# A change to a kernel

A Trainium2 kernel in Tile. Each change is traced through the code before it is run; then its result is given, and at the end why.

## The inputs

The reference program's inputs, by name, type and shape:

~~~text
L0_attn_x_seq: float32 [4, 1024, 128]
L0_attn_Wq: float32 [128, 128]
L0_attn_bq: float32 [128]
L0_attn_Wk: float32 [128, 128]
L0_attn_bk: float32 [128]
L0_attn_Wv: float32 [128, 128]
L0_attn_bv: float32 [128]
L0_attn_gamma: float32 []
L0_ffn_w_router: float32 [8, 128]
L0_ffn_w1: float32 [8, 128, 176]
L0_ffn_w2: float32 [8, 176, 128]
L0_ffn_w3: float32 [8, 128, 176]
L0_c: float32 [4, 128]
L0_wmod: float32 [128, 768]
L1_attn_Wq: float32 [4, 128, 128]
L1_attn_bq: float32 [4, 128]
L1_attn_Wk: float32 [4, 128, 128]
L1_attn_bk: float32 [4, 128]
L1_attn_Wv: float32 [4, 128, 128]
L1_attn_bv: float32 [4, 128]
L1_attn_Wo: float32 [4, 128, 128]
L1_attn_bo: float32 [4, 128]
L1_attn_W1: float32 [4, 128, 512]
L1_attn_b1: float32 [4, 512]
L1_attn_W2: float32 [4, 512, 128]
L1_attn_b2: float32 [4, 128]
L1_attn_g1: float32 [4, 128]
L1_attn_be1: float32 [4, 128]
L1_attn_g2: float32 [4, 128]
L1_attn_be2: float32 [4, 128]
L1_attn_gf: float32 [128]
L1_attn_bef: float32 [128]
L1_ffn_Wr: float32 [128, 8]
L1_ffn_br: float32 [8]
L1_ffn_W1: float32 [8, 128, 256]
L1_ffn_b1: float32 [8, 256]
L1_ffn_W2: float32 [8, 256, 128]
L1_ffn_b2: float32 [8, 128]
L1_c: float32 [4, 128]
L1_wmod: float32 [128, 768]
L2_attn_W_write: float32 [128, 128]
L2_attn_W_read: float32 [128, 128]
L2_attn_W_beta: float32 [1, 128]
L2_attn_decay: float32 [1]
L2_ffn_Wr: float32 [128, 8]
L2_ffn_br: float32 [8]
L2_ffn_W1: float32 [8, 128, 512]
L2_ffn_b1: float32 [8, 512]
L2_ffn_W2: float32 [8, 512, 128]
L2_ffn_b2: float32 [8, 128]
L2_c: float32 [4, 128]
L2_wmod: float32 [128, 768]
L3_attn_Wq: float32 [128, 128]
L3_attn_bq: float32 [128]
L3_attn_Wk: float32 [128, 128]
L3_attn_bk: float32 [128]
L3_attn_Wv: float32 [128, 128]
L3_attn_bv: float32 [128]
L3_attn_Wa: float32 [1, 128]
L3_attn_ba: float32 [1]
L3_attn_Wb: float32 [1, 128]
L3_attn_bb: float32 [1]
L3_attn_Wg: float32 [128, 128]
L3_attn_bg: float32 [128]
L3_attn_Wo: float32 [128, 128]
L3_attn_bo: float32 [128]
L3_ffn_Wp1: float32 [128, 128]
L3_ffn_bp1: float32 [128]
L3_ffn_Wp2: float32 [128, 8]
L3_ffn_bp2: float32 [8]
L3_ffn_W1: float32 [8, 128, 256]
L3_ffn_b1: float32 [8, 256]
L3_ffn_W2: float32 [8, 256, 128]
L3_ffn_b2: float32 [8, 128]
L3_ffn_Wo: float32 [128, 128]
L3_ffn_bo: float32 [128]
L3_c: float32 [4, 128]
L3_wmod: float32 [128, 768]
~~~

## The kernel

This version passes the check below. Parts that the changes do not touch are left out, as marked.

~~~python
from contextlib import ExitStack
import numpy as np
import concourse.bass as bass
import concourse.tile as tile
from concourse import mybir
from concourse._compat import with_exitstack
F32 = mybir.dt.float32
I32 = mybir.dt.int32
AF = mybir.ActivationFunctionType
ALU = mybir.AluOpType
AX = mybir.AxisListType
P = 128
B = 4
T = 1024
NS = T // P
NT = B * T
NC = NT // 512
NTL = NT // P
E = 8
L0H = 176
L0J = E * L0H // P
L1L = 4
BIG = 3.0e38
def _layout(spec):
    at, n = {}, 0
    for name, width in spec:
        at[name] = (n, n + width)
        n += width
    return at, n
_CONST, _CONST_N = _layout(
    [("ident", P), ("mu", P), ("sl", P), ("lvl", 7 * P), ("e_ji", P), ("e_ij", P), ("row1", P),
     ("n128", 1), ("p1", 1), ("pidx", 1), ("iota8", E), ("rank8", E),
     ("hm", 4), ("hsel", 16), ("bm", P), ("vm", 4 * P)]
)
_COLS_SPEC = [(f"c{i}", B) for i in range(4)] + [("l0_bq", 1), ("l0_bk", 1)]
# ... lines 36 to 40 left out
_COLS, _COLS_N = _layout(_COLS_SPEC)
_ROWS, _ROWS_N = _layout(
# ... lines 43 to 59 left out
def _constants():
    i = np.arange(P)
    out = np.zeros((P, _CONST_N), np.float32)
    def put(name, a):
        lo, hi = _CONST[name]
        out[:, lo:hi] = np.asarray(a, np.float32).reshape(P, hi - lo)
    row, col = i[:, None], i[None, :]
    put("ident", row == col)
    put("mu", row <= col)
    put("sl", col < row)
    lvl = []
    for k in range(7):
        s = 1 << k
        lvl.append((row // (2 * s) == col // (2 * s)) & ((row // s) % 2 == 1) & ((col // s) % 2 == 0))
    put("lvl", np.stack(lvl, 1))
    put("e_ji", np.maximum(col - row, 0))
# ... lines 76 to 88 left out
    def __init__(self, kind, tile_):
        self.kind, self.t, self.free_at = kind, tile_, 0.0
class Flow:
    LATENCY = 0.12
    TABLE = 1.3
    SLACK = 0.1
    def __init__(self):
        self.clock = dict.fromkeys(("PE", "DVE", "ACT", "POOL", "SP"), 0.0)
        self.free, self.marks, self.table = {}, {}, None
    def stock(self, kind, tiles):
        self.free[kind] = [Buf(kind, t) for t in tiles]
    def give(self, *bufs):
        for b in bufs:
            b.free_at = self.at
            self.free[b.kind].append(b)
    def mark(self, key, later=0.0):
        self.marks[key] = self.at + later
    def _start(self, chain):
        want = chain["want"]
        if want is None:
            return chain["t"]
        what, arg = want
        if what in ("rank", "spawn"):
            return chain["t"]
        if what == "run":
            table, arg = arg
            late = self.TABLE if table and table != self.table else 0.0
            return min(max(self.clock[e], chain["t"]) for e in arg) + late
        if what == "wait":
            return max(chain["t"], self.marks[arg]) if arg in self.marks else None
        kind, n = arg
        have = self.free[kind]
# ... lines 121 to 123 left out
    def run(self, chains):
        live = [{"gen": g, "t": 0.0, "want": None, "rank": 0.0, "no": i} for i, g in enumerate(chains)]
        while live:
            ready, asked = [], set()
            for c in sorted(live, key=lambda c: (c["rank"], c["no"])):
                if c["want"] is not None and c["want"][0] == "take":
                    kind = c["want"][1][0]
                    if kind in asked:
                        continue
                    asked.add(kind)
                s = self._start(c)
                if s is not None:
                    ready.append((s, c))
            assert ready, [c["want"] for c in live]
            first = min(s for s, _ in ready)
            at, c = next((s, c) for s, c in ready if s <= first + self.SLACK)
            got = None
            if c["want"] is None or c["want"][0] == "rank":
                self.at = c["t"]
            elif c["want"][0] == "spawn":
                self.at = c["t"]
                live.append({"gen": c["want"][1], "t": c["t"], "want": None, "rank": c["rank"], "no": c["no"]})
            elif c["want"][0] == "run":
                end = c["t"]
                table, costs = c["want"][1]
                if table and table != self.table:
                    self.table = table
                    self.clock["ACT"] += self.TABLE
                for e, cost in costs.items():
                    self.clock[e] = max(self.clock[e], c["t"]) + cost
                    end = max(end, self.clock[e])
                c["t"] = self.at = end + self.LATENCY
            elif c["want"][0] == "wait":
                c["t"] = self.at = at
            else:
                kind, n = c["want"][1]
                self.free[kind].sort(key=lambda b: b.free_at)
                got = [self.free[kind].pop(0) for _ in range(n)]
                c["t"] = self.at = at
            try:
                c["want"] = c["gen"].send(got)
                if c["want"][0] == "rank":
                    c["rank"] = c["want"][1]
            except StopIteration:
                live.remove(c)
def run(table=None, **engines):
    return ("run", (table, engines))
def take(kind, n=1):
    return ("take", (kind, n))
def one(kind):
    (b,) = yield take(kind)
    return b
def rank(r):
    return ("rank", r)
def spawn(chain):
    return ("spawn", chain)
def wait(key):
    return ("wait", key)
def mm_len(n, m=P):
    return max(n, m) * 0.00167 + 0.01
def dve_len(n):
    return 0.16 + 0.00104 * n
def act_len(n):
    return 0.25 + 0.00083 * n
def pool_len(n):
    return 0.2 + 0.0021 * n
TR_LEN = 0.11
@with_exitstack
def adaln_stack_kernel(ctx: ExitStack, tc: tile.TileContext, a):
    nc = tc.nc
    V, S, G, PE = nc.vector, nc.scalar, nc.gpsimd, nc.tensor
    cp = ctx.enter_context(tc.tile_pool(name="const", bufs=1))
    dram = ctx.enter_context(tc.tile_pool(name="dram", bufs=1, space=bass.MemoryType.DRAM))
    lnp = ctx.enter_context(tc.tile_pool(name="norm", bufs=2))
    sm = ctx.enter_context(tc.tile_pool(name="small", bufs=2))
    psp = ctx.enter_context(tc.tile_pool(name="psum", bufs=6, space=bass.MemoryType.PSUM))
    acp = ctx.enter_context(tc.tile_pool(name="pacc", bufs=2, space=bass.MemoryType.PSUM))
    uid = [0]
    wk = None
    def new(pool, shape, tag, dt=F32, **kw):
        uid[0] += 1
        return pool.tile(shape, dt, tag=tag, name=f"{tag}_{uid[0]}", **kw)
    def work(tag, shape=(P, 512), **kw):
        return new(wk, list(shape), tag, **kw)
    def norm_tile(tag):
        return new(lnp, [P, 512], tag)
    def once(tag, shape, **kw):
        return new(wk, list(shape), tag, bufs=1, **kw)
    def small(tag, shape):
        return new(sm, list(shape), tag)
    def ps(shape=(P, 512)):
        t = new(psp, [P, 512], "ps")
        n = int(np.prod(shape[1:]))
        v = t[: shape[0], :n]
        if len(shape) == 3:
            v = v.rearrange("p (a b) -> p a b", a=shape[1])
        return v
    def acc():
        return new(acp, [P, 512], "acc")
    def mm(out, lhsT, rhs, start=True, stop=True):
        PE.matmul(out, lhsT, rhs, start=start, stop=stop)
    def rep(ap, n):
        return ap.unsqueeze(1).to_broadcast([ap.shape[0], n, ap.shape[1]])
    def spread(ap, n):
        return ap.unsqueeze(2).to_broadcast([ap.shape[0], ap.shape[1], n])
    def v4(t):
        return t.rearrange("p (a b) -> p a b", b=P)
    x = cp.tile([P, NT], F32, name="x")
    h = cp.tile([P, NT], F32, name="h")
    cst = cp.tile([P, _CONST_N], F32, name="cst")
    cols = cp.tile([P, _COLS_N], F32, name="cols")
    rows = cp.tile([P, _ROWS_N], F32, name="rows")
# ... lines 236 to 238 left out
    def K(name):
        lo, hi = _CONST[name]
        return cst[:, lo:hi]
    def C(name, k=0):
        lo, _ = _COLS[name]
        return cols[:, lo + k : lo + k + 1]
    def R(name):
        lo, hi = _ROWS[name]
        return rows[:, lo:hi]
    ident, mu, sl = K("ident"), K("mu"), K("sl")
    ones = cp.tile([P, P], F32, name="ones")
    V.memset(ones, 1.0)
    mean_w = cp.tile([P, P], F32, name="mean_w")
    V.memset(mean_w, 1.0 / P)
    eps5 = cp.tile([P, 1], F32, name="eps5")
    V.memset(eps5, 1e-5)
    mhalf = cp.tile([P, 4], F32, name="mhalf")
    G.memset(mhalf, -0.5)
    def steps(t):
        return t.rearrange("p (b n i) -> p b n i", b=B, n=NS)
    x4, h4 = steps(x), steps(h)
    def chunk(t, c):
        return t[:, c * 512 : (c + 1) * 512]
# ... lines 262 to 264 left out
    def load_weights(i, pool):
        n = (_W0["w2"][1], _W1_N, _W2_N, _W3_N)[i]
        t = new(pool, [P, n], f"w{i}", bufs=1)
        for lo in range(0, n, 2048):
            hi = min(lo + 2048, n)
            nc.sync.dma_start(t[:, lo:hi], a[f"w{i}"][:, lo:hi])
        wts[i] = t
    def W(i, name, k=None, width=P):
        lo, hi = (_W0, _W1, _W2, _W3)[i][name]
        return wts[i][:, lo:hi] if k is None else wts[i][:, lo + k * width : lo + (k + 1) * width]
    late = ExitStack()
    late.__enter__()
    wp1 = late.enter_context(tc.tile_pool(name="weights1", bufs=1))
    early = ExitStack()
    early.__enter__()
    wp0 = early.enter_context(tc.tile_pool(name="weights0", bufs=1))
    load_weights(0, wp0)
    mods = []
    with tc.tile_pool(name="modp", bufs=2) as mp:
        for i in range(4):
# ... lines 285 to 292 left out
            md = cp.tile([P, 6, B], F32, name=f"mod{i}")
# ... lines 294 to 296 left out
            for k in (2, 5):
# ... lines 298 to 304 left out
                V.tensor_tensor(md[:, k, :], ng, sg, ALU.mult)
            mods.append(md)
    load_weights(1, wp1)
    load_weights(2, cp)
    load_weights(3, cp)
    def bcast(col4, tiles=4):
        out = ps((P, tiles, P))
        for t in range(tiles):
            mm(out[:, t, :], col4[:, t : t + 1].to_broadcast([P, P]), ident)
        return out
    def colsum(sq, weight):
        out = ps((P, 4))
        for t in range(4):
            mm(out[:, t : t + 1], sq[:, t, :], weight[:, 0:1])
        return out
    def layernorm(src, dst, affine):
# ... lines 321 to 328 left out
        S.activation(sd, var, AF.Sqrt, bias=eps5)
# ... lines 330 to 334 left out
        if len(affine) == 1:
            S.activation(dst, v4(xn), AF.Identity, scale=affine[0][0], bias=affine[0][1])
        else:
            for t in range(4):
                S.activation(
                    dst[:, t, :], xn[:, t * P : (t + 1) * P], AF.Identity, scale=affine[t][0], bias=affine[t][1]
                )
    def mod_col(i, k, b):
        return mods[i][:, k, b : b + 1]
    def ln_step(i, n):
        layernorm(x4[:, :, n, :], h4[:, :, n, :], [(mod_col(i, 1, b), mod_col(i, 0, b)) for b in range(B)])
    def ln_chunk(i, c):
        b = c // 2
        layernorm(v4(chunk(x, c)), v4(chunk(h, c)), [(mod_col(i, 4, b), mod_col(i, 3, b))])
    def add_gated_step(i, n, val):
        for b in range(B):
            V.scalar_tensor_tensor(x4[:, b, n, :], val[:, b, :], mod_col(i, 2, b), x4[:, b, n, :], ALU.mult, ALU.add)
    def add_gated_chunk(i, c, val):
        V.scalar_tensor_tensor(chunk(x, c), val, mod_col(i, 5, c // 2), chunk(x, c), ALU.mult, ALU.add)
    def gather(idx, table, width, tag):
# ... lines 355 to 359 left out
        for b in range(B):
# ... lines 361 to 363 left out
            )
            out.append(w)
        return out
    def flow():
        return Flow()
    def banks():
        return [ps() for _ in range(6)] + [acc() for _ in range(2)]
    def stock(fl, kind, n, shape=(P, B, P), dt=F32):
        fl.stock(kind, [new(wk, list(shape), f"{kind}{i}", bufs=1, dt=dt) for i in range(n)])
    def norm_stock(fl, n):
        fl.stock("xt", [v4(norm_tile(("ln_xc", "ln_sq", "ln_xn")[i % 3])) for i in range(n)])
        for kind, shape in (("st", (P, 4, 6)), ("mv", (P, 4, 2)), ("ve", (P, 4)), ("rs", (P, 4))):
            stock(fl, kind, 2, shape)
    def flat(t):
        return t.rearrange("p a b -> p (a b)")
    def norm(fl, src, dst, affine):
# ... lines 380 to 382 left out
        yield run(PE=4 * TR_LEN)
# ... lines 384 to 386 left out
        yield run(ACT=act_len(512))
        S.copy(xt, p)
        fl.give(pb)
        st, mv = (yield from one("st")), (yield from one("mv"))
        ve, rs = (yield from one("ve")), (yield from one("rs"))
        yield run(DVE=4 * dve_len(P) + 5 * 0.16)
# ... lines 393 to 397 left out
        yield run(POOL=1.0)
        G.tensor_tensor(rs.t, ve.t, mhalf, ALU.pow)
        yield run(DVE=4 * dve_len(P))
# ... lines 401 to 407 left out
        yield run(PE=4 * TR_LEN)
# ... lines 409 to 411 left out
        if len(affine) == 1:
            yield run(ACT=act_len(512) + 0.1)
            S.activation(dst, p, AF.Identity, scale=affine[0][0], bias=affine[0][1])
        else:
            yield run(ACT=4 * act_len(P) + 0.4)
            for t in range(4):
                S.activation(dst[:, t, :], p[:, t, :], AF.Identity, scale=affine[t][0], bias=affine[t][1])
        fl.give(pb)
    def first_max(v, m, oh, r):
        n = v.shape[1]
        V.tensor_reduce(m, v, AX.X, ALU.max)
        V.tensor_tensor(oh, v, spread(m, E), ALU.is_equal)
        V.tensor_tensor(oh, oh, rep(K("rank8"), n), ALU.mult)
        V.tensor_reduce(r, oh, AX.X, ALU.max)
        V.tensor_tensor(oh, oh, spread(r, E), ALU.is_equal)
    def route_stock(fl):
        stock(fl, "rt", 2, (P, 4, B * E))
        stock(fl, "rm", 2, (P, 3, B))
        stock(fl, "gt", 2, (E, 512))
        fl.stock("gd", [dram.tile([E, 512], F32, name=f"gd{uid[0]}_{i}") for i in range(3)])
        uid[0] += 1
    def normalise(p, s):
        V.tensor_reduce(s, p, AX.X, ALU.add)
        V.reciprocal(s, s)
        V.tensor_tensor(p, p, spread(s, E), ALU.mult)
    def route(fl, n, wr, bias):
# ... lines 438 to 442 left out
        yield run(PE=4 * mm_len(E))
        for b in range(B):
            mm(lg[:, b, :], h4[:, b, n, :], wr)
        yield run(DVE=0.5)
        if bias is not None:
            V.tensor_tensor(p, lg, rep(bias, B), ALU.add)
            lg = p
        V.tensor_reduce(m, lg, AX.X, ALU.max)
        V.tensor_tensor(p if bias is None else rest, lg, spread(m, E), ALU.subtract)
        fl.give(pb)
        if bias is None:
            yield run("exp", ACT=0.3)
            S.activation(p, p, AF.Exp)
# ... lines 456 to 462 left out
            V.tensor_tensor(p, p, oh1, ALU.mult)
        else:
            ex = yield from one("ex")
            yield run("exp", ACT=0.3)
# ... lines 467 to 477 left out
        yield run(PE=4 * TR_LEN)
# ... lines 479 to 481 left out
        yield run(ACT=act_len(512))
        S.copy(gt.t, pb.t[:E, :])
        fl.give(pb)
        yield run(SP=0.2)
# ... lines 486 to 488 left out
    def l0():
# ... lines 490 to 509 left out
        V.tensor_copy(dw, pw[:, P - 1 : P])
        V.tensor_tensor(pw[:, :P], pw[:, :P], mu, ALU.mult)
        dec, grow, g128 = pw[:, :P], pw[:, P : 2 * P], pw[:, 2 * P :]
        fl = flow()
        psum = banks()
        fl.stock("ps", psum[:7])
        fl.stock("po", psum[7:])
        norm_stock(fl, 3)
        route_stock(fl)
        fl.stock("o", [v4(norm_tile(tag)) for tag in ("ln_xc", "ln_sq", "ln_xn")])
        for kind, n in (("q", 2), ("k", 1), ("kd", 2), ("at", 2), ("qs", 2)):
            stock(fl, kind, n)
        stock(fl, "va", 2, (P, B, P + 1))
# ... lines 523 to 529 left out
        def affine(k):
            return [(mod_col(0, k + 1, b), mod_col(0, k, b)) for b in range(B)]
        def prep(w):
            for n in range(w, NS, 2):
                yield rank(n - 2)
                yield from norm(fl, x4[:, :, n, :], h4[:, :, n, :], affine(0))
                yield from prep_step(n)
        def prep_step(n):
# ... lines 538 to 546 left out
            va, kd = (yield from one("va")), (yield from one("kd"))
            pv, pk = yield take("ps", 2)
            yield run(PE=4 * mm_len(P) + 4 * TR_LEN)
            for b in range(B):
# ... lines 551 to 553 left out
            yield run(DVE=dve_len(512), ACT=act_len(512))
            V.tensor_tensor(va.t[:, :, :P], v4(pv.t), rep(R("l0_bv"), B), ALU.add)
            S.activation(kd.t, v4(pk.t), AF.Copy, scale=dw)
            fl.give(pv, pk)
            at = yield from one("at")
            pb = yield from one("ps")
            yield run(PE=4 * mm_len(P))
            for b in range(B):
                mm(v4(pb.t)[:, b, :], kb.t[:, b, :], qb.t[:, b, :])
            yield run(DVE=dve_len(512))
            V.tensor_tensor(at.t, v4(pb.t), rep(dec, B), ALU.mult)
            fl.give(pb, kb)
            qs = None
            if n:
                qs = yield from one("qs")
                yield run(POOL=pool_len(512))
                G.tensor_tensor(qs.t, qb.t, rep(grow, B), ALU.mult)
            fl.give(qb)
            ready[n] = va, kd, at, qs
            fl.mark(("prep", n))
        def halves_of(pbs):
            return [pb.t[:, : 2 * (P + 1)].rearrange("p (a b) -> p a b", a=2) for pb in pbs]
        def state():
            for n in range(NS - 1):
                yield rank(n - 2)
                yield wait(("prep", n))
                va, kd, _, _ = ready[n]
                s = yield from one("s")
                pbs = yield take("ps", 2)
                yield run(PE=4 * mm_len(P + 1))
                for b in range(B):
                    mm(halves_of(pbs)[b // 2][:, b % 2, :], kd.t[:, b, :], va.t[:, b, :])
                yield run(DVE=2 * dve_len(2 * P + 2))
                for i, p in enumerate(halves_of(pbs)):
                    b2 = slice(2 * i, 2 * i + 2)
                    if n:
                        V.scalar_tensor_tensor(s.t[:, b2, :], states[n - 1].t[:, b2, :], g128, p, ALU.mult, ALU.add)
                    else:
                        V.tensor_copy(s.t[:, b2, :], p)
                fl.give(*pbs)
                states[n] = s
                fl.mark(("s", n))
        def attn():
            for n in range(NS):
                yield rank(n - 1)
                yield wait(("prep", n))
                va, kd, at, qs = ready.pop(n)
                if n:
                    yield wait(("s", n - 1))
                s = states[n - 1]
                o = yield from one("o")
                pbs = yield take("ps", 2)
                yield run(PE=(8 if n else 4) * mm_len(P + 1))
                for b in range(B):
                    p = halves_of(pbs)[b // 2][:, b % 2, :]
                    mm(p, at.t[:, b, :], va.t[:, b, :], True, n == 0)
                    if n:
                        mm(p, qs.t[:, b, :], s.t[:, b, :], False, True)
                rds = yield take("rd", 2)
                yield run(DVE=0.7)
                for rd, p in zip(rds, halves_of(pbs)):
                    V.tensor_scalar(rd.t, p[:, :, P], 1e-6, None, ALU.add)
                    V.reciprocal(rd.t, rd.t)
                yield run(ACT=4 * act_len(P))
                for b in range(B):
                    p = halves_of(pbs)[b // 2][:, b % 2, :P]
                    S.activation(o.t[:, b, :], p, AF.Copy, scale=rds[b // 2].t[:, b % 2 : b % 2 + 1])
                fl.give(*pbs, *rds, at)
                if n:
                    fl.give(qs)
                if n < NS - 1:
                    yield wait(("s", n))
                fl.give(va, kd)
                if n:
                    fl.give(s)
                pb = yield from one("ps")
                yield run(PE=4 * TR_LEN)
                for b in range(B):
                    PE.transpose(v4(pb.t)[:, b, :], o.t[:, b, :], ident)
                fl.give(o)
                yield run(DVE=4 * dve_len(P))
                add_gated_step(0, n, v4(pb.t))
                fl.give(pb)
                fl.mark(("x", n))
        def router():
            for n in range(NS):
                yield rank(n)
                yield wait(("x", n))
                yield from norm(fl, x4[:, :, n, :], h4[:, :, n, :], affine(3))
                gt, gd = yield from route(fl, n, W(0, "wr"), None)
                fl.give(gt)
                routed[n] = gd
                fl.mark(("routed", n))
        def gate_loads():
            for n in range(NS):
                yield rank(n)
                yield wait(("gates", n))
                yield wait(("routed", n))
                gd = routed.pop(n)
                for j in range(L0J):
                    g = yield from one("gate")
                    lo = j * P
                    cuts = [lo] + [e * L0H for e in range(E + 1) if lo < e * L0H < lo + P] + [lo + P]
                    yield run(SP=0.2 * len(cuts))
                    for c0, c1 in zip(cuts, cuts[1:]):
                        e = c0 // L0H
                        nc.sync.dma_start(g.t[c0 - lo : c1 - lo, :], gd.t[e, :].partition_broadcast(c1 - c0))
                    gates[n, j] = g
                    fl.mark(("gate", n, j), 3.0)
                fl.give(gd)
        def experts(w, ways):
            for i in range(w, NS * L0J, ways):
                n, j = divmod(i, L0J)
                yield rank(n + 4 + j / L0J)
                yield wait(("gate", n, j))
                hn = h4[:, :, n, :]
                u = yield from one("fu")
                pa, pb = yield take("ps", 2)
                yield run(PE=2 * mm_len(512))
                mm(v4(pa.t), W(0, "w1", j), hn)
                mm(v4(pb.t), W(0, "w3", j), hn)
                yield run("silu", ACT=act_len(512))
                S.activation(u.t, pa.t, AF.Silu)
                yield run(DVE=dve_len(512))
                V.tensor_tensor(u.t, u.t, pb.t, ALU.mult)
                fl.give(pa, pb)
                g = gates.pop((n, j))
                yield run(POOL=pool_len(512))
                G.tensor_tensor(u.t, u.t, g.t, ALU.mult)
                fl.give(g)
                if n not in pos:
                    pos[n] = None
                    pos[n] = [(yield from one("po")), 0]
                    fl.mark(("po", n))
                yield wait(("po", n))
                yield run(PE=mm_len(512))
                po, k = pos[n]
                mm(po.t, W(0, "w2", j), u.t, k == 0, k == L0J - 1)
                pos[n][1] += 1
                fl.give(u)
                if k == L0J - 1:
                    yield run(DVE=4 * dve_len(P))
                    for b in range(B):
                        V.scalar_tensor_tensor(
                            x4[:, b, n, :], v4(po.t)[:, b, :], mod_col(0, 5, b), x4[:, b, n, :], ALU.mult, ALU.add
                        )
                    fl.give(po)
        fl.run([state(), attn(), prep(0), prep(1), router(), gate_loads()] + [experts(w, 4) for w in range(4)])
    def l1_attn():
        y4 = h4
        fl = flow()
        for kind, n in (("q", 3), ("k", 3), ("kt", 2), ("v", 2), ("rb", 2), ("fe", 2), ("tmp", 2), ("rde", 1),
                        ("at", 8), ("y1", 2), ("fu", 3)):
            stock(fl, kind, n)
        psum = banks()
        fl.stock("ps", psum[:3])
        fl.stock("acc", psum[3:4])
        fl.stock("sp", psum[4:])
        norm_stock(fl, 3)
        fl.stock("z", [v4(norm_tile(tag)) for tag in ("ln_xc", "ln_sq", "ln_xn")])
        stock(fl, "qx", 2, (P, 4, B, P))
        stock(fl, "vz", 2, (P, B, 544))
        stock(fl, "rd", 2, (P, B, 16))
        for b in fl.free["vz"]:
            G.memset(b.t, 0.0)
        kv, ks = once("kv", (P, B, P)), once("ks", (P, B))
        ahead, behind = -3, 1
        def first():
            for n in range(NS):
                yield rank(n + ahead)
                yield from norm(fl, x4[:, :, n, :], y4[:, :, n, :], [(mod_col(1, 1, b), mod_col(1, 0, b)) for b in range(B)])
                fl.mark(("y", 0, n))
        def prep(which):
            for l in range(L1L):
                for n in range(which, NS, 2):
                    yield rank(l * NS + n + ahead)
                    yield wait(("y", l, n))
                    yield from prep_step(l, n)
        def prep_step(l, n):
            yn = y4[:, :, n, :]
            qb, kb = (yield from one("q")), (yield from one("k"))
            es = yield take("fe", 2)
            for e, o, nm in zip(es, (qb, kb), "qk"):
                pb = yield from one("ps")
                yield run(PE=mm_len(512))
                mm(v4(pb.t), W(1, "w" + nm, l), yn)
                yield run(DVE=dve_len(512), ACT=act_len(512))
                V.tensor_scalar(flat(e.t), pb.t, C(f"l1_b{nm}{l}"), 0.0, ALU.add, ALU.min)
                S.activation(flat(o.t), pb.t, AF.Relu, bias=C(f"l1_b{nm}{l}"))
                fl.give(pb)
            vb = yield from one("v")
            vp = yield from one("ps")
            yield run(PE=4 * mm_len(P))
            for b in range(B):
                mm(v4(vp.t)[:, b, :], y4[:, b, n, :], W(1, "wv", l))
            yield run("exp", ACT=2 * act_len(512))
            for e in es:
                S.activation(e.t, e.t, AF.Exp)
            yield run(POOL=2 * pool_len(512))
            for e, o in zip(es, (qb, kb)):
                G.tensor_tensor(o.t, o.t, e.t, ALU.add)
            fl.give(*es)
            q, k = qb.t, kb.t
            lo = _ROWS["l1_bv"][0] + l * P
            yield run(DVE=dve_len(512))
            V.tensor_tensor(vb.t, v4(vp.t), rep(rows[:, lo : lo + P], B), ALU.add)
            fl.give(vp)
            kt = yield from one("kt")
            kp = yield from one("ps")
            yield run(PE=4 * TR_LEN)
            for b in range(B):
                PE.transpose(v4(kp.t)[:, b, :], k[:, b, :], ident)
            yield run(ACT=act_len(512))
            S.copy(kt.t, v4(kp.t))
            fl.give(kp)
            if n or l:
                yield wait(("ks", l, n - 1) if n else ("ks", l - 1, NS - 1))
            qc = yield from one("tmp")
            cb = yield from one("ps")
            cum = v4(cb.t)
            yield run(PE=4 * mm_len(P))
            for b in range(B):
                mm(cum[:, b, :], kt.t[:, b, :], mu)
            if n:
                yield run(DVE=4 * dve_len(P) + 0.15)
                for b in range(B):
                    V.scalar_tensor_tensor(
                        qc.t[:, b, :], cum[:, b, :], ks[:, b : b + 1], q[:, b, :], ALU.add, ALU.mult
                    )
                V.tensor_tensor(ks, ks, cum[:, :, P - 1], ALU.add)
            else:
                yield run(DVE=dve_len(512) + 0.15)
                V.tensor_tensor(qc.t, cum, q, ALU.mult)
                V.tensor_copy(ks, cum[:, :, P - 1])
            fl.mark(("ks", l, n))
            fl.give(cb)
            rd = yield from one("rd")
            db = yield from one("ps")
            den = db.t[:, : B * 16].rearrange("p (a b) -> p a b", a=B)
            yield run(PE=4 * mm_len(16))
            for b in range(B):
                mm(den[:, b, :], qc.t[:, b, :], K("hsel"))
            fl.give(qc)
            yield run(DVE=0.8)
            V.tensor_scalar(rd.t, den, 1e-6, None, ALU.add)
            V.reciprocal(rd.t, rd.t)
            fl.give(db)
            rde = yield from one("rde")
            yield run(POOL=0.6)
            G.tensor_copy(rde.t.rearrange("p b (h e) -> p (b h) e", e=8), spread(rd.t.rearrange("p b h -> p (b h)"), 8))
            fl.give(rd)
            rb = yield from one("rb")
            rp = yield from one("ps")
            yield run(PE=4 * TR_LEN)
            for b in range(B):
                PE.transpose(v4(rp.t)[:, b, :], rde.t[:, b, :], ident)
            fl.give(rde)
            yield run(ACT=act_len(512))
            S.copy(rb.t, v4(rp.t))
            fl.give(rp)
            qx, vz = (yield from one("qx")), (yield from one("vz"))
            yield run(ACT=4 * act_len(512), POOL=4 * 0.45)
            for s in range(4):
                S.activation(qx.t[:, s, :, :], q, AF.Copy, scale=K("hm")[:, s : s + 1])
            for b in range(B):
                to = vz.t[:, b, :].rearrange("p (j r) -> p j r", r=136)[:, :, :P]
                G.tensor_copy(
                    to.rearrange("p j (g s) -> p j g s", s=32)[:, :, :, :8],
                    vb.t[:, b, :].rearrange("p (g j e) -> p j g e", g=4, j=4),
                )
            ready[l, n] = (qb, kb, kt, vb, rb, qx, vz)
            fl.mark(("prep", l, n))
        ready = {}
        ats, nums = {}, {}
        every = [(l, n) for l in range(L1L) for n in range(NS)]
        def scores():
            for l, n in every:
                yield rank(l * NS + n)
                yield wait(("prep", l, n))
                k, qx = ready[l, n][1].t, ready[l, n][5].t
                for b in range(B):
                    sps = yield take("sp", 4)
                    yield run(PE=mm_len(512) + 0.2)
                    for d in (2, 3, 1, 0):
                        g = slice(32 * d, 32 * d + 32)
                        mm(v4(sps[d].t), k[g, b, :], qx[g, :, b, :])
                    ats[l, n, b] = [sps, None, None]
                    fl.mark(("scores", l, n, b))
        def mask_dve():
            for l, n in every:
                yield rank(l * NS + n)
                for b in range(B):
                    yield wait(("scores", l, n, b))
                    sps = ats[l, n, b][0]
                    at3 = yield take("at", 3)
                    yield run(DVE=3 * dve_len(512))
                    for d in range(3):
                        V.tensor_tensor(at3[d].t, v4(sps[d].t), rep(mu, 4), ALU.mult)
                    fl.give(*sps[:3])
                    ats[l, n, b][1] = at3
                    fl.mark(("dve", l, n, b))
        def mask_act():
            for l, n in every:
                yield rank(l * NS + n)
                for b in range(B):
                    yield wait(("scores", l, n, b))
                    sp = ats[l, n, b][0][3]
                    a = yield from one("at")
                    yield run(ACT=act_len(512))
                    S.copy(a.t, v4(sp.t))
                    fl.give(sp)
                    yield run(POOL=pool_len(512))
                    G.tensor_tensor(a.t, a.t, rep(mu, 4), ALU.mult)
                    ats[l, n, b][2] = a
                    fl.mark(("act", l, n, b))
        def state():
            for l, n in every:
                yield rank(l * NS + n)
                yield wait(("prep", l, n))
                _, _, kt, vb, _, _, _ = ready[l, n]
                if n < NS - 1:
                    if n:
                        t = yield from one("tmp")
                    kp = yield from one("ps")
                    yield run(PE=4 * mm_len(P))
                    for b in range(B):
                        mm(v4(kp.t)[:, b, :], kt.t[:, b, :], vb.t[:, b, :])
                    if n:
                        yield run(DVE=dve_len(512))
                        V.tensor_tensor(t.t, v4(kp.t), rep(K("bm"), B), ALU.mult)
                        fl.give(kp)
                        yield wait(("inter", l, n))
                        yield run(POOL=pool_len(512))
                        G.tensor_tensor(kv, kv, t.t, ALU.add)
                        fl.give(t)
                    else:
                        if l:
                            yield wait(("inter", l - 1, NS - 1))
                        yield run(DVE=dve_len(512))
                        V.tensor_tensor(kv, v4(kp.t), rep(K("bm"), B), ALU.mult)
                        fl.give(kp)
                fl.give(kt, vb)
                fl.mark(("kv", l, n))
        def values():
            for l, n in every:
                yield rank(l * NS + n)
                nb = yield from one("acc")
                num = v4(nb.t)
                yield wait(("prep", l, n))
                if n:
                    yield wait(("kv", l, n - 1))
                    q = ready[l, n][0].t
                    yield run(PE=4 * mm_len(P))
                    for b in range(B):
                        PE.matmul(
                            num[:, b, :], kv[:, b, :], q[:, b, :], start=b == 0, stop=False, skip_group_check=True
                        )
                    fl.mark(("inter", l, n))
                for b in range(B):
                    yield wait(("dve", l, n, b))
                    yield wait(("act", l, n, b))
                    _, at3, a = ats.pop((l, n, b))
                    at4 = at3 + [a]
                    vz = ready[l, n][6].t
                    yield run(PE=4 * mm_len(P) + 0.3)
                    for s in range(4):
                        for d in (3, 2, 1, 0):
                            g = slice(32 * d, 32 * d + 32)
                            PE.matmul(
                                num[g, b, :], vz[:, b, s * P + 32 * d : s * P + 32 * d + 32], at4[d].t[:, s, :],
                                start=n == 0 and s == 0 and b == 0, stop=s == 3, skip_group_check=True,
                            )
                    fl.give(*at4)
                nums[l, n] = nb
                fl.mark(("num", l, n))
        def attn_out():
            for l, n in every:
                yield rank(l * NS + n)
                yield wait(("num", l, n))
                nb = nums.pop((l, n))
                qb, kb, kt, vb, rb, qx, vz = ready.pop((l, n))
                at = yield from one("tmp")
                yield run(DVE=dve_len(512))
                V.tensor_tensor(at.t, v4(nb.t), rb.t, ALU.mult)
                fl.give(nb, qb, kb, rb, qx, vz)
                z = yield from one("z")
                pb = yield from one("ps")
                yield run(PE=mm_len(512))
                mm(v4(pb.t), W(1, "wo", l), at.t)
                fl.give(at)
                yield run(DVE=dve_len(512))
                V.scalar_tensor_tensor(z.t, v4(pb.t), C(f"l1_bo{l}"), y4[:, :, n, :], ALU.add, ALU.add)
                fl.give(pb)
                ready["z", l, n] = z
                fl.mark(("z", l, n))
        def tail(which):
            for l in range(L1L):
                for n in range(which, NS, 2):
                    yield rank(l * NS + n + behind)
                    yield wait(("z", l, n))
                    yield from tail_step(l, n, ready.pop(("z", l, n)))
        def tail_step(l, n, z):
            y1 = yield from one("y1")
            yield from norm(fl, z.t, y1.t, [(C(f"l1_g1{l}"), C(f"l1_be1{l}"))])
            fl.give(z)
            po = yield from one("ps")
            for f in range(4):
                u = yield from one("fu")
                pb = yield from one("ps")
                yield run(PE=mm_len(512))
                mm(pb.t, W(1, "w1", 4 * l + f), flat(y1.t))
                yield run("gelu", ACT=act_len(512))
                S.activation(flat(u.t), pb.t, AF.Gelu, bias=C(f"l1_b1{l}", f))
                fl.give(pb)
                yield run(PE=mm_len(512))
                mm(po.t, W(1, "w2", 4 * l + f), flat(u.t), f == 0, f == 3)
                fl.give(u)
            yield run(DVE=dve_len(512))
            V.scalar_tensor_tensor(flat(y1.t), po.t, C(f"l1_b2{l}"), flat(y1.t), ALU.add, ALU.add)
            fl.give(po)
            yn = y4[:, :, n, :]
            yield from norm(fl, y1.t, yn, [(C(f"l1_g2{l}"), C(f"l1_be2{l}"))])
            fl.give(y1)
            fl.mark(("y", l + 1, n))
            if l == L1L - 1:
                o = yield from one("y1")
                yield from norm(fl, yn, o.t, [(C("l1_gf"), C("l1_bef"))])
                yield run(DVE=4 * dve_len(P))
                add_gated_step(1, n, o.t)
                fl.give(o)
        chains = [attn_out(), state(), values(), mask_dve(), mask_act(), scores()]
        fl.run(chains + [tail(0), tail(1), prep(0), prep(1), first()])
    def l1_ffn():
        fl = flow()
        psum = banks()
        fl.stock("ps", psum[:6])
        fl.stock("po", psum[6:])
        norm_stock(fl, 3)
        route_stock(fl)
        stock(fl, "ex", 2, (P, B, E))
        stock(fl, "fu", 6, (P, 512))
        stock(fl, "gate", 12, (P, 512))
        routed, gates, pos = {}, {}, {}
        def router():
            for n in range(NS):
                yield rank(n - 1)
# ... lines 1000 to 1009 left out
        def gate_loads():
            for n in range(NS):
                yield rank(n)
                yield wait(("gates", n))
                yield wait(("routed", n))
                gd = routed.pop(n)
                for e in range(E):
                    g = yield from one("gate")
# ... lines 1018 to 1022 left out
        def experts(w, ways):
            for i in range(w, NS * E, ways):
# ... lines 1025 to 1027 left out
                hn = h4[:, :, n, :]
                g = gates.pop((n, e))
                us = yield take("fu", 2)
                for j, u in enumerate(us):
                    pa = yield from one("ps")
# ... lines 1033 to 1055 left out
    def tri_inverse(fl, key, cl, w):
        lvl, lv = K("lvl"), {}
        def masks():
            for k in range(7):
                b = yield from one(f"lv{w}")
                yield run(POOL=pool_len(512))
                G.tensor_tensor(b.t, cl.t, rep(lvl[:, k * P : (k + 1) * P], B), ALU.mult)
                lv[k] = b
                fl.mark((key, k))
            fl.give(cl)
# ... lines 1066 to 1069 left out
        yield run(PE=4 * TR_LEN)
        for b in range(B):
            PE.transpose(v4(pb.t)[:, b, :], lv[0].t[:, b, :], ident)
        yield run(DVE=dve_len(512))
        V.tensor_tensor(ub.t, rep(ident, B), v4(pb.t), ALU.subtract)
        fl.give(lv[0], pb)
        for k in range(1, 7):
            yield wait((key, k))
            tb, db = (yield from one("iT")), (yield from one("iD"))
            pd, pt = yield take("ps", 2)
            yield run(PE=4 * mm_len(P) + 4 * TR_LEN)
            for b in range(B):
# ... lines 1082 to 1084 left out
            yield run(ACT=2 * act_len(512))
            S.copy(db.t, v4(pd.t))
            S.copy(tb.t, v4(pt.t))
            fl.give(pd, pt, lv[k])
            nb = yield from one("iU")
# ... lines 1090 to 1098 left out
    def log_sigmoid(out, v, tag):
        n = v.shape[1]
        t = small(tag + "t", (P, n))
        V.tensor_scalar(t, v, -1.0, None, ALU.mult)
        V.tensor_tensor(t, t, v, ALU.min)
        S.activation(t, t, AF.Exp)
        S.activation(t, t, AF.Ln, bias=ones[:, 0:1])
        V.scalar_tensor_tensor(out, v, 0.0, t, ALU.min, ALU.subtract)
    def delta_stock(fl, ways):
        fl.stock("ps", banks())
        norm_stock(fl, 3)
        for kind, n in (("iU", 2 * ways + 1), ("iT", ways), ("iD", ways), ("cl", ways)):
            stock(fl, kind, n)
        for w in range(ways):
            stock(fl, f"lv{w}", 2)
        stock(fl, "rn", ways, (P, 4))
        stock(fl, "ns", 2, (P, 4))
    def unit_keys(fl, src, kt, kf):
        pb = yield from one("ps")
        yield run(PE=4 * TR_LEN)
        for b in range(B):
            PE.transpose(v4(pb.t)[:, b, :], src[:, b, :], ident)
        yield run(ACT=act_len(512))
        S.copy(kt, v4(pb.t))
        fl.give(pb)
        st, mv = (yield from one("st")), (yield from one("mv"))
        ns, rn = (yield from one("ns")), (yield from one("rn"))
        yield run(DVE=4 * dve_len(P) + 7 * 0.16)
# ... lines 1127 to 1133 left out
        yield run(POOL=1.0)
        G.tensor_tensor(rn.t, ns.t, mhalf, ALU.pow)
        yield run(DVE=4 * dve_len(P))
# ... lines 1137 to 1140 left out
        yield run(PE=4 * TR_LEN)
        for b in range(B):
            PE.transpose(v4(pb.t)[:, b, :], kt[:, b, :], ident)
        yield run(ACT=act_len(512))
        S.copy(kf, v4(pb.t))
        fl.give(pb)
    def add_gated(fl, i, n, val):
        yield run(DVE=4 * dve_len(P))
        add_gated_step(i, n, val)
    def norms(fl, i, early, w):
        for n in range(w, NS, 2):
            yield rank(n - early)
            affine = [(mod_col(i, 1, b), mod_col(i, 0, b)) for b in range(B)]
            yield from norm(fl, x4[:, :, n, :], h4[:, :, n, :], affine)
            fl.mark(("h", n))
    def l2_attn():
# ... lines 1157 to 1161 left out
        S.activation(up, K("e_ji"), AF.Exp, scale=lg)
        V.tensor_tensor(up, up, mu, ALU.mult)
        de_row = once("l2_der", (P, P))
        S.activation(de_row, K("row1"), AF.Exp, scale=lg)
# ... lines 1166 to 1171 left out
        fl = flow()
# ... lines 1173 to 1179 left out
        def prep(w):
            for n in range(w, NS, ways):
                yield rank(n - 2)
                yield wait(("h", n))
                yield from prep_step(n, w)
        def prep_step(n, w):
# ... lines 1186 to 1209 left out
            for b in range(B):
                V.scalar_tensor_tensor(cl.t[:, b, :], gm[:, b, :], be.t[:, b : b + 1], lo, ALU.mult, ALU.mult)
            V.tensor_tensor(am.t, gm, rep(up, B), ALU.mult)
            fl.give(pb)
            kbd, kdw, kde = (yield from one("kbd")), (yield from one("kdw")), (yield from one("kde"))
            def side():
# ... lines 1216 to 1224 left out
                if n:
                    G.tensor_tensor(kde.t, kf.t, rep(de_row, B), ALU.mult)
                fl.give(kt, kf)
                fl.mark(("side", n))
# ... lines 1229 to 1246 left out
        def state():
            for n in range(NS):
# ... lines 1249 to 1270 left out
                if n < NS - 1:
# ... lines 1272 to 1277 left out
                    if n:
                        V.scalar_tensor_tensor(s.t, states[n - 1].t, ctd, v4(pb.t), ALU.mult, ALU.add)
                    else:
                        V.tensor_copy(s.t, v4(pb.t))
                    fl.give(pb)
# ... lines 1283 to 1285 left out
        def out():
            for n in range(NS):
                yield rank(n - 1)
                yield wait(("vn", n))
                _, _, am, _, _, kde = ready.pop(n)
                vn, s = news.pop(n), states[n - 1]
                o, o2 = (yield from one("o")), (yield from one("o2"))
                pb = yield from one("ps")
                yield run(PE=(8 if n else 4) * mm_len(P))
                for b in range(B):
                    mm(v4(pb.t)[:, b, :], vn.t[:, b, :], am.t[:, b, :], True, n == 0)
                    if n:
                        mm(v4(pb.t)[:, b, :], s.t[:, b, :], kde.t[:, b, :], False, True)
                yield run(ACT=act_len(512))
                S.copy(o.t, v4(pb.t))
                fl.give(pb, vn, am, kde)
                pb = yield from one("ps")
# ... lines 1303 to 1313 left out
    def pick(lg, tag):
        oh = once(tag + "oh", (P, B, E))
        first_max(lg, small(tag + "m", (P, B)), oh, small(tag + "r", (P, B)))
        V.tensor_tensor(oh, oh, rep(K("iota8"), B), ALU.mult)
        i = small(tag + "i", (P, B))
        V.tensor_reduce(i, oh, AX.X, ALU.add)
        return i
    def l2_ffn():
# ... lines 1322 to 1329 left out
        lg = small("pk", (P, B, E))
        V.tensor_tensor(lg, p, rep(R("l2f_br"), B), ALU.add)
        ws = gather(pick(lg, "pk"), a["g2"], G2_N, "g2")
        for c in range(NC):
# ... lines 1334 to 1344 left out
    def l3_attn():
        z4 = steps(once("z", (P, NT)))
        ways = 3
        fl = flow()
# ... lines 1349 to 1358 left out
        def gates():
            for n in range(NS):
                yield rank(n - 9)
                yield wait(("h", n))
                pb = yield from one("ps")
                yield run(PE=mm_len(512))
                mm(v4(pb.t), W(3, "wg"), h4[:, :, n, :])
                yield run("sigmoid", ACT=act_len(512))
                S.activation(z4[:, :, n, :], v4(pb.t), AF.Sigmoid, bias=C("l3_bg"))
                fl.give(pb)
                fl.mark(("z", n))
        def prep(w):
            for n in range(w, NS, ways):
                yield rank(n - 2)
                yield wait(("h", n))
                yield from prep_step(n, w)
        def prep_step(n, w):
# ... lines 1376 to 1388 left out
            for half in range(2):
# ... lines 1390 to 1395 left out
                b2 = slice(2 * half, 2 * half + 2)
                V.tensor_tensor(vb.t[:, b2, :], p[:, :, :P], rep(R("l3_bv"), 2), ALU.add)
                V.tensor_tensor(abt[:, b2, :], p[:, :, P:], rep(R("l3_bab"), 2), ALU.add)
                fl.give(pb)
            yield wait(("z", NS - 1))
# ... lines 1401 to 1413 left out
            yield run(PE=mm_len(4))
            mm(pb.t[:, :B], mu, la.t)
            yield run(DVE=0.18)
            V.tensor_copy(cum.t, pb.t[:, :B])
# ... lines 1418 to 1438 left out
            yield run(ACT=act_len(512))
            S.copy(lo.t, v4(pb.t))
            fl.give(pb)
            cl = yield from one("cl")
# ... lines 1443 to 1453 left out
            def side():
# ... lines 1455 to 1458 left out
                if n < NS - 1:
                    for b in range(B):
                        G.tensor_scalar(kdw.t[:, b, :], kt.t[:, b, :], up.t[:, b, P - 1 : P], None, ALU.mult)
                G.tensor_tensor(up.t, up.t, rep(mu, B), ALU.mult)
                if n:
                    for b in range(B):
# ... lines 1465 to 1489 left out
        def state():
            for n in range(NS):
# ... lines 1492 to 1513 left out
                if n < NS - 1:
# ... lines 1515 to 1520 left out
                    if n:
                        for b in range(B):
# ... lines 1523 to 1525 left out
                            )
                    else:
                        V.tensor_copy(r.t, v4(pb.t))
                    fl.give(pb)
# ... lines 1530 to 1534 left out
                if n < NS - 1:
# ... lines 1536 to 1540 left out
                    yield run(ACT=act_len(512))
                    S.copy(s.t, v4(pb.t))
                    fl.give(pb)
                    states[n] = s
                fl.mark(("s", n))
        def out():
            for n in range(NS):
                yield rank(n - 1)
                yield wait(("un", n))
                un, ut = news.pop(n)
                pb = yield from one("ps")
                yield run(PE=4 * TR_LEN)
                for b in range(B):
                    PE.transpose(v4(pb.t)[:, b, :], un.t[:, b, :], ident)
                yield run(ACT=act_len(512))
                S.copy(ut.t, v4(pb.t))
                fl.give(pb)
                yield wait(("r", n))
                fl.give(un)
                _, _, _, _, kt, up, crow, qb = ready.pop(n)
                o, o2 = (yield from one("o")), (yield from one("o2"))
                pb = yield from one("ps")
# ... lines 1563 to 1573 left out
                pb = yield from one("ps")
                yield run(PE=(8 if n else 4) * mm_len(P))
                for b in range(B):
                    mm(v4(pb.t)[:, b, :], kt.t[:, b, :], up.t[:, b, :], True, n == 0)
# ... lines 1578 to 1593 left out
    def l3_ffn():
# ... lines 1595 to 1599 left out
        S.activation(hid, p, AF.Gelu, bias=C("l3_fbp1"))
# ... lines 1601 to 1603 left out
        lg = small("pk", (P, B, E))
        V.tensor_tensor(lg, p, rep(R("l3f_bp2"), B), ALU.add)
        m = small("pkm", (P, B))
        V.tensor_reduce(m, lg, AX.X, ALU.max)
# ... lines 1608 to 1635 left out
    for i, half in enumerate([l0, l1_attn, l1_ffn, l2_attn, l2_ffn, l3_attn, l3_ffn]):
        if half is l1_attn:
            early.close()
        if half is l2_attn:
            late.close()
        with tc.tile_pool(name=f"half{i}", bufs=2) as wk:
            half()
def _packed(inputs):
    d = {k: np.asarray(v) for k, v in inputs.items()}
    f = np.float32
    def pack(at, n, parts):
        out = np.zeros((P, n), f)
        for name, v in parts.items():
            lo, hi = at[name]
            v = np.asarray(v)
            v = v.reshape(v.shape[0], -1)
            out[: v.shape[0], lo:hi] = v
        return out
    def by_rows(w):
        return w.reshape(-1, P, w.shape[-1]).transpose(1, 0, 2)
# ... lines 1656 to 1674 left out
    }
    out["rows"] = np.concatenate([rows[k].reshape(-1) for k in _ROWS]).astype(f, copy=False)
    for i in range(4):
        out[f"wmod{i}"] = np.ascontiguousarray(d[f"L{i}_wmod"])
# ... lines 1679 to 1701 left out
    def table(pre):
        w1, w2 = d[pre + "W1"], d[pre + "W2"]
        nf = w1.shape[2] // P
        return np.concatenate([
            w1, w2.reshape(E, nf, P, P).transpose(0, 2, 1, 3).reshape(E, P, nf * P),
            d[pre + "b1"].reshape(E, nf, P).transpose(0, 2, 1), d[pre + "b2"].reshape(E, P, 1),
        ], 2).reshape(E * P, -1)
# ... lines 1709 to 1711 left out
def kernel(**inputs):
# ... lines 1713 to 1718 left out
    aps = {
        k: nc.dram_tensor(f"in_{k}", v.shape, _mybir.dt.from_np(v.dtype), kind="ExternalInput").ap()
        for k, v in arrays.items()
    }
    aps["out"] = nc.dram_tensor("out_x", (P, NT), F32, kind="ExternalOutput").ap()
# ... lines 1724 to 1728 left out
~~~

## The check

Each version is built for the chip and then run in the instruction-level simulator with its race detector on. The run must end, and the outputs must be finite and agree with the reference within bounds. A version can fail by a data race, a semaphore race, a deadlock, NaN or inf, wrong values, a read of memory that it has not written, or a refusal by the build. The simulator fills memory that was never written with NaN and refuses most reads of bytes that still belong to an earlier tile. Tile gives a tile its slot at its first write; tiles of one tag take their slots in the order in which the code first writes them, while other ready work may be reordered; a deadlock over slots is found when the kernel is built.

## Change 1, to the kernel above

~~~diff
--- before.py
+++ after.py
@@ -708,7 +708,7 @@
         psum = banks()
         fl.stock("ps", psum[:3])
         fl.stock("acc", psum[3:4])
-        fl.stock("sp", psum[4:])
+        fl.stock("sp", [psum[4:]])
         norm_stock(fl, 3)
         fl.stock("z", [v4(norm_tile(tag)) for tag in ("ln_xc", "ln_sq", "ln_xn")])
         stock(fl, "qx", 2, (P, 4, B, P))
@@ -832,24 +832,31 @@
                 yield wait(("prep", l, n))
                 k, qx = ready[l, n][1].t, ready[l, n][5].t
                 for b in range(B):
-                    sps = yield take("sp", 4)
-                    yield run(PE=mm_len(512) + 0.2)
+                    quad = yield from one("sp")
+                    yield run(PE=mm_len(512) + 0.3)
+                    mm(v4(quad.t[3])[:, 0, 0:1], k[96:, b, :], qx[96:, 0, b, 0:1])
                     for d in (2, 3, 1, 0):
                         g = slice(32 * d, 32 * d + 32)
-                        mm(v4(sps[d].t), k[g, b, :], qx[g, :, b, :])
-                    ats[l, n, b] = [sps, None, None]
+                        mm(v4(quad.t[d]), k[g, b, :], qx[g, :, b, :])
+                    ats[l, n, b] = [quad, None, None]
                     fl.mark(("scores", l, n, b))
+        def through(quad):
+            if half_read.pop(quad, None) is None:
+                half_read[quad] = fl.at
+                return
+            fl.give(quad)
+        half_read = {}
         def mask_dve():
             for l, n in every:
                 yield rank(l * NS + n)
                 for b in range(B):
                     yield wait(("scores", l, n, b))
-                    sps = ats[l, n, b][0]
+                    quad = ats[l, n, b][0]
                     at3 = yield take("at", 3)
                     yield run(DVE=3 * dve_len(512))
                     for d in range(3):
-                        V.tensor_tensor(at3[d].t, v4(sps[d].t), rep(mu, 4), ALU.mult)
-                    fl.give(*sps[:3])
+                        V.tensor_tensor(at3[d].t, v4(quad.t[d]), rep(mu, 4), ALU.mult)
+                    through(quad)
                     ats[l, n, b][1] = at3
                     fl.mark(("dve", l, n, b))
         def mask_act():
@@ -857,11 +864,11 @@
                 yield rank(l * NS + n)
                 for b in range(B):
                     yield wait(("scores", l, n, b))
-                    sp = ats[l, n, b][0][3]
+                    quad = ats[l, n, b][0]
                     a = yield from one("at")
                     yield run(ACT=act_len(512))
-                    S.copy(a.t, v4(sp.t))
-                    fl.give(sp)
+                    S.copy(a.t, v4(quad.t[3]))
+                    through(quad)
                     yield run(POOL=pool_len(512))
                     G.tensor_tensor(a.t, a.t, rep(mu, 4), ALU.mult)
                     ats[l, n, b][2] = a
~~~

### Trace

1. The hunks, in order.
- Hunk 1: `fl.stock("sp", [psum[4:]])` makes one `Buf` whose `.t` is a list of four PSUM tiles: `psum[4]` and `psum[5]` (tag `ps`) and `psum[6]` and `psum[7]` (tag `acc`).
- Hunk 2a: `scores` takes `one("sp")`, its cost goes from +0.2 to +0.3, and a one-column matmul into `quad.t[3]` is added before the `d` loop. `ats` now holds `quad`.
- Hunk 2b: new `through` and `half_read`. `mask_dve` reads `quad.t[0..2]` and calls `through`.
- Hunk 3: `mask_act` reads `quad.t[3]` and calls `through` in place of `fl.give(sp)`.

2. Is the stock still well formed? `stock` does `[Buf(kind, t) for t in tiles]`, so a list of one list gives one `Buf`. `one` unpacks `(b,) = yield take(kind)` with n = 1. The tail of `_start` is left out. The printed take branch sorts on `free_at` and pops, and never touches `.t`. `banks()` is unchanged at 6 + 2 = 8 tiles in pools of `bufs=6` and `bufs=2`, so no slot is added. `v4(quad.t[d])` applies to a tile as `v4(sps[d].t)` did.

3. Does `through` give the quad back exactly once per trip? `Buf` defines no `__eq__`, so it hashes by identity. `half_read` is bound before `fl.run` starts the generators.
- Trip (0,0,0): the first caller pops None, stores `fl.at` and returns. The second pops a float, which is not None even at 0.0, and gives.
- Trip (0,0,1): `scores` cannot take the quad until that give, so the dict is empty again.
- Trip (2,3,1) and the last trip (3,7,3) run the same way, 4·8·4 = 128 trips with two calls each.

Both calls come after their reads are traced. The next matmuls are therefore traced after all four reads, and Tile orders them behind those reads.

4. Can the planner stall, tripping `assert ready`? The old `take("sp", 4)` needed all four buffers, meaning both readers' gives. The new take waits for the same two events. The readers' `take("at", 3)` and `one("at")` are unchanged, with 8 `at` buffers. The +0.1 shifts the trace order only. The order of data still rests on the `wait`, `mark`, `take` and `give` lines, which stay.

5. The tile-to-`d` mapping does change. In the old code `fl.give(*sps[:3])` and `fl.give(sp)` stamped different `free_at` values, and the pool was sorted on them. When `mask_act` gave first, the old `sps[3]` became the next `sps[0]`, so banks rotated among the `d` values. Now the map is fixed: d0 → `psum[4]`, d1 → `psum[5]`, d2 → `psum[6]`, d3 → `psum[7]`. Every trip still has four distinct tiles for four row tiles.

6. First writes. Trip (0,0,0) used to write d = 2, 3, 1, 0, that is `psum[6]`, `[7]`, `[5]`, `[4]`. It now writes `psum[7]` first (the new matmul), then `[6]`, `[7]`, `[5]`, `[4]`. Could a slot wait close a cycle? The tag `acc` has two slots and two tiles in this half. Both slots belong to `l0`'s tiles, whose accessors depend on nothing in `l1_attn`, so either order gets a slot once those are released.

7. Is the added matmul legal?
- The stationary operand `k[96:, b, :]` is [32, 128] in SBUF from partition 96.
- The moving operand `qx[96:, 0, b, 0:1]` is [32, 1] from partition 96, since `qx` is (P, 4, B, P). Both operands start at the same partition, so this is row tile 96.
- The output `v4(quad.t[3])[:, 0, 0:1]` is [128, 1] fp32 in PSUM from partition 0, 4 bytes per partition at a bank start.
- K = 32, M = 128 and N = 1 agree.

An fp32 matmul with N = 1 has the form of `colsum`'s `mm(out[:, t : t + 1], ...)`, though whether `colsum` is called lies in omitted lines. The Trainium skill does not say that one column is refused, and a refusal for this shape remains a small open risk.

8. Are its inputs written? `k` is `kb.t`, written by the Relu and then by `G.tensor_tensor(o.t, o.t, e.t, ALU.add)`. `qx.t[:, 0, :, :]` is written over all partitions by the `s = 0` activation. Both are traced before `fl.mark(("prep", l, n))`, and `scores` waits on that mark. The bytes read are a subset of what d = 3 reads.

9. Does it alter values? `mm` defaults to `start=True, stop=True`, so it opens and closes its own group. The d = 3 matmul follows, also with `start=True`, and writes all 512 columns on 128 partitions. The Trainium skill, page "PSUM — Partial Sum Buffer", states that a first matmul clears the written-bits of its bank and overwrites, and that matmuls start and complete in program order. Column 0 is overwritten, not doubled. Tile's write-after-write edge on `psum[7]` keeps the two in that order, and `S.copy` reads after both.

10. Bank conflict among the TensorE neighbours? The same page warns that different row tiles must not write one bank at once. The trip's sequence is row 96 → `psum[7]`, row 64 → `psum[6]`, row 96 → `psum[7]`, row 32 → `psum[5]`, row 0 → `psum[4]`. The two writes to `psum[7]` share row tile 96.

Across trips, each write waits for the previous trip's reader of that bank (ScalarE for `psum[7]`, VectorE for the others), and that reader waited for the earlier matmul. Under the fixed map of step 5 a bank never changes row tile either. The other TensorE neighbours write `psum[0..2]` (`ps`) and `psum[3]` (`values`), which are different banks. Against `l0`'s last use of the slot, the tile release orders the first write.

11. Engine against engine: the new write to `psum[7]` on trip b+1 meets `S.copy` of trip b only through Tile's write-after-read dependency. That dependency exists because the copy is traced before `through(quad)` can release the quad. VectorE reads banks d0 to d2 and ScalarE reads d3, so the two readers never share a bank. No explicit semaphore is added or removed.

12. Weighing. No fault follows from the printed lines. The riskiest new access is the one-column write into `quad.t[3]`. The overwrite by `mm(v4(quad.t[d]), ...)` at d = 3 with `start=True` from the same row tile closes it for values, and `through(quad)` placed after `S.copy` closes it for order. What remains is a possible build refusal of the small matmul, and the changed trace order from the new cost. The version should pass.

Verdict before the run: it passes the check (chance of passing: 87 in 100).

### Result

The version passed the check. It also gave the right result on a Trainium2 chip.

## Why change 1 passed

A near version failed with a data race:

~~~text
PsumBankConflict: PSUM bank conflict (core 0): PE WRITE(acc_150_2185) and the earlier PE WRITE(acc_150_2185) both use PSUM bank 6, partitions 0-31, and nothing orders them: the earlier instruction is PE instruction #790 and engine PE is only synchronized with PE instructions through #787. PSUM collision: two Tensor Engine matmuls from different row tiles (stationary operands at SBUF partitions 0 and 96, tiling mode 32x128) write the same PSUM bank quadrant (partitions 0-127 and 0-127) without ordering. The PE array runs different row tiles of one tiling mode concurrently; on trn2 this is NRT error 1004 (PSUM_COLLISION) at 4 or more fp32 columns per matmul and silently wrong sums at 1-2 colum [cut]
~~~

From that version to this one:

~~~diff
--- before.py
+++ after.py
@@ -835,5 +835,5 @@
                     quad = yield from one("sp")
                     yield run(PE=mm_len(512) + 0.3)
-                    mm(v4(quad.t[3])[:, 0, 0:1], k[:32, b, :], qx[:32, 0, b, 0:1])
+                    mm(v4(quad.t[3])[:, 0, 0:1], k[96:, b, :], qx[96:, 0, b, 0:1])
                     for d in (2, 3, 1, 0):
                         g = slice(32 * d, 32 * d + 32)
@@ -842,10 +842,9 @@
                     fl.mark(("scores", l, n, b))
         def through(quad):
-            if quad in half_read:
-                half_read.remove(quad)
-                fl.give(quad)
-            else:
-                half_read.append(quad)
-        half_read = []
+            if half_read.pop(quad, None) is None:
+                half_read[quad] = fl.at
+                return
+            fl.give(quad)
+        half_read = {}
         def mask_dve():
             for l, n in every:
~~~

The weakest place is the added one-column matmul. It writes `quad.t[3]`, and two matmuls later the `d` loop (order 2, 3, 1, 0) writes that tile again, with no reader between them.

The Trainium skill, page "PSUM — Partial Sum Buffer", gives the rule: matmuls from different row tiles must not write one bank at once, and software has to synchronize them. The message states the same rule, although that page also says PSUM writes land in issue order.

Here the operands are `k[96:, b, :]` and `qx[96:, 0, b, 0:1]`. The `d = 3` write uses `slice(96, 128)`, so both writes come from row tile 96. The `start=True` default of `mm` then makes `d = 3` overwrite column 0.

The near version read `k[:32, b, :]` and `qx[:32, 0, b, 0:1]`. Its message names stationary operands at partitions 0 and 96, both writing `acc_150_2185` in bank 6. An `acc` tile fits `quad.t[3]`, which is `psum[7]`. Only the one-column matmul and the `d = 3` matmul write that tile, so they are the pair. The earlier, #790, is the one-column matmul, because `S.copy` stands between a `d = 3` write and the next trip's first write. PE was synchronized only through #787. The other lines of the diff do not bear on this: with `half_read` as a list or as a dict, `through` gives the quad back on its second call.

The passing version also uses row tile 0, at `d = 0`, but that write goes to its own tile, `quad.t[0]`. The near version on a chip: not run.

The trace in hindsight. The forecast was right. Step 10 decided it: "The two writes to `psum[7]` share row tile 96."

The result settles the doubt of step 7: the build accepted the one-column matmul, and the chip gave the right result. It also settles the changed trace order left open in step 12.

Step 3's claim that `Buf` defines no `__eq__` rested partly on left-out lines, since only `__init__` is printed. Step 2 rested on the unprinted tail of `_start`, as it said. The write-after-write edge of step 9 does not close the risk alone: the near version wrote one tile twice and still collided.

To carry over. When a change adds a matmul into a PSUM tile that a nearby 32-row matmul also writes, with no reader between them, compare the start partitions of the two stationary operands. If both run in one tiling mode and write the same PSUM bank quadrant, they must be the same row tile, or the two writes need separate banks, or a wait or an explicit drain between them.
